# A change to a kernel

A Trainium2 kernel in raw Bass. Each change is traced through the code before it is run; then its result is given, and at the end why.

## The kernel

This version passes the check below.

~~~python
from contextlib import ExitStack
import concourse.bass as bass
from concourse import mybir
F32 = mybir.dt.float32
I32 = mybir.dt.int32
ALU = mybir.AluOpType
ACT = mybir.ActivationFunctionType
def build_tower(nc, dense, ids, tables, w_top1, b_top1, w_top2, b_top2, w_top3, w1, b1, w2, b2, out, gram_rows):
    B, DC = dense.shape
    NF = len(tables)
    K = tables[0].shape[1]
    H = w1.shape[0]
    N1, N2 = w_top1.shape[1], w_top2.shape[1]
    P = 128
    Q = P // K
    BT = P // Q
    UB = BT // 2
    TILES = B // P
    C1, C2 = N1 // P, N2 // P
    GA, GT = 8, 10
    T0 = 2 * GA
    assert NF == 2 * GA + GT and K == 32 and H == P
    def n_pairs(n):
        return n * (n + 1) // 2
    R_AA, R_UU = 0, n_pairs(GA)
    R_TT = 2 * n_pairs(GA)
    R_ONE = R_TT + n_pairs(GT)
    R1 = R_ONE + 1
    assert R1 == P
    N_AU = GA * GA
    R2 = N_AU + T0
    RS = R1 + R2
    L1, L2 = 1 + NF, GT + 1
    QS = NF + 2
    X_T = R1
    X_AU = X_T + T0 * GT
    RW = X_AU + N_AU
    NC2 = GT // 2
    NV = NF + NC2
    G0 = 7 * T0
    G1 = N_AU + 3 * T0
    assert RW <= 512 and 2 * N_AU == P and (GT - 7) * T0 == G1 - N_AU
    WA, WT = GA // 2 - 1, GT // 2 - 1
    S_U = GA + WA
    S_T = 2 * S_U
    SLOTS = S_T + GT + WT
    UNITS = 4
    with ExitStack() as ctx:
        def sb(name, shape, dt=F32):
            return ctx.enter_context(nc.sbuf_tensor(name, shape, dt))
        def ps(name):
            return ctx.enter_context(nc.psum_tensor(name, [P, 512], F32))
        def sem(name):
            return ctx.enter_context(nc.semaphore(name))
        early = sb("early", [P, NF * NF + 2 * NF * H])
        w1_raw = early[:, 0:NF * NF]
        w2_raw = early[:, NF * NF:NF * NF + NF * H]
        w2_t = early[:, NF * NF + NF * H:]
        m1 = early[:, 0:L1 * P]
        m2 = early[:, L1 * P:(L1 + NC2) * P]
        ms = early[:, (L1 + NC2) * P:(L1 + NC2 + GT) * P]
        assert (L1 + NC2 + GT) * P <= NF * NF + 2 * NF * H
        pairs = sb("pairs", [P, UNITS, UB, RS])
        block_e = sb("block_e", [P, UNITS, UB, Q, QS])
        cin = sb("cin", [P, NF * RW])[:]
        cross = sb("cross", [P, GT * N_AU])[:]
        w1_sym = sb("w1_sym", [P, RW])[:]
        gw_rows = sb("gw_rows", [P, G0 + G1])[:]
        cubic_w = sb("cubic_w", [P, NV, H])
        gram_w = sb("gram_w", [P, 3, H])
        gram = sb("gram", [P, 2, P])
        rows_e = sb("rows_e", [P, 2, NF * K])
        emb_t = sb("emb_t", [P, SLOTS, BT])
        wt1 = sb("wt1", [P, 3, N1])
        wt2 = sb("wt2", [P, C1, N2])
        wt3 = sb("wt3", [P, C2])
        dense_rows = sb("dense_rows", [P, TILES, DC])
        dense_t = sb("dense_t", [P, B])
        z_sb = sb("z_sb", [P, 2, P])
        h1_sb = sb("h1_sb", [P, C1, P])
        h2_sb = sb("h2_sb", [P, C2, P])
        y_all = sb("y_all", [1, B])
        ids_all = sb("ids_all", [P, TILES, NF], I32)
        ident = sb("ident", [P, P])
        bias1 = sb("bias1", [P, C1])
        bias2 = sb("bias2", [P, C2])
        bias_in = sb("bias_in", [P, 2])
        bias_z = sb("bias_z", [P, 1])
        ring = [ps(f"ring{i}") for i in range(4)]
        z2_bank, z1_bank = ps("z2_bank"), ps("z1_bank")
        h2_bank = ps("h2_bank")
        emb_p = ps("emb_p")
        def view(base, off, *dims):
            return bass.AP(base.tensor, base.offset + off, [list(base.ap[0])] + [list(d) for d in dims])
        pairs_flat = [pairs[:, u].rearrange("p b r -> p (b r)") for u in range(UNITS)]
        block_flat = [block_e[:, u].rearrange("p b q f -> p (b q f)") for u in range(UNITS)]
        emb = emb_t[:].rearrange("p s b -> p (s b)")
        ids_in, w1_in, w2_in, b_in = sem("ids_in"), sem("w1_in"), sem("w2_in"), sem("b_in")
        dense_in, mlp_in = sem("dense_in"), sem("mlp_in")
        gathered = [[sem(f"gathered_{part}{slot}") for part in ("au", "t")] for slot in range(2)]
        gram_out, gram_in, y_out = sem("gram_out"), sem("gram_in"), sem("y_out")
        ident0, ident_ready = sem("ident0"), sem("ident_ready")
        zeroed, init_ready, padded = sem("zeroed"), sem("init_ready"), sem("padded")
        w1_ready, gw_ready, bias_ready = sem("w1_ready"), sem("gw_ready"), sem("bias_ready")
        fold1, fold2 = sem("fold1"), sem("fold2")
        emb_ready, pairs_ready = sem("emb_ready"), sem("pairs_ready")
        ring_full, z_full, h2_full, y_full = sem("ring_full"), sem("z_full"), sem("h2_full"), sem("y_full")
        drained, diag_ready = sem("drained"), sem("diag_ready")
        z_ready, h2_ready, y_ready = sem("z_ready"), sem("h2_ready"), sem("y_ready")
        F_DENSE = 0
        F_W2T = F_DENSE + 2
        F_GW = F_W2T + -(-NF // 4)
        F_CIN = F_GW + 1
        F_M0 = F_CIN + NF
        HALF = 6
        F_CW = F_M0 + 2 * HALF
        F_T1 = F_CW + -(-NV // 4)
        PER_TILE = 2 * HALF + C1
        def half_fill(k, h):
            if k == 0:
                return F_M0 + h * HALF
            first = F_T1 + (k - 1) * PER_TILE
            return first + C1 + h * HALF if k == TILES - 1 else first + h * (HALF + C1)
        def layer1_fill(k):
            return F_T1 + k * PER_TILE + (HALF if k < TILES - 2 else 0)
        def half_end(k, h):
            return half_fill(k, h) + HALF
        PLAN = [(1, 0, 4), (1, 4, 4), (2, 0, 8), (1, 8, 4), (1, 12, 4), (2, 8, 8)]
        assert len(PLAN) == HALF
        EMB_AU, EMB = 5, 8
        MADE_AU, MADE_H0, MADE = 14, 20, 26
        N_INIT = Q + 1
        N_W1, N_GW = 21, 3
        N_FOLD1, N_FOLD2 = 35, 31
        WARM_UP = 24
        def rotations(n, d):
            if d == 0:
                return [(0, n, 0)]
            if 2 * d == n:
                return [(0, d, 0)]
            return [(0, n - d, 0), (n - d, d, n)]
        def batch(k):
            return slice(k * P, (k + 1) * P)
        def diagonal(source, at, u, h, q, c0, n):
            lanes = slice(q * K, (q + 1) * K)
            return (view(block_flat[u][lanes], q * QS + 1 + c0, [Q * QS, UB], [1, n]),
                    view(source[lanes], at * BT + h * UB, [1, UB], [BT, n]))
        block = ctx.enter_context(nc.Block())
        @block.sync
        def _(sp):
            sp.dma_start(ids_all[:], ids.rearrange("(t p) f -> p t f", p=P)).then_inc(ids_in, 16)
            sp.dma_start(w1_raw, w1.rearrange("h i j -> h (i j)")).then_inc(w1_in, 16)
            sp.dma_start(w2_raw, w2.rearrange("h i l -> h (i l)")).then_inc(w2_in, 16)
            sp.dma_start(bias_in[:, 0:1], b1.rearrange("(h a) -> h a", a=1)).then_inc(b_in, 16)
            sp.dma_start(bias_in[:, 1:2], b2.rearrange("(h a) -> h a", a=1)).then_inc(b_in, 16)
            sp.dma_start(wt1[:, 0:2, :], w_top1[0:2 * P, :].rearrange("(c p) n -> p c n", p=P)).then_inc(mlp_in, 16)
            sp.wait_ge(padded, 2)
            sp.dma_start(wt1[0:DC, 2, :], w_top1[2 * P:2 * P + DC, :]).then_inc(mlp_in, 16)
            sp.dma_start(wt2[:], w_top2.rearrange("(c p) n -> p c n", p=P)).then_inc(mlp_in, 16)
            with nc.allow_non_contiguous_dma(reason="small vectors onto the partitions"):
                sp.dma_start(wt3[:], w_top3.rearrange("(c p) a -> p (c a)", p=P)).then_inc(mlp_in, 16)
                sp.dma_start(bias1[:], b_top1.rearrange("(c p) -> p c", p=P)).then_inc(mlp_in, 16)
                sp.dma_start(bias2[:], b_top2.rearrange("(c p) -> p c", p=P)).then_inc(mlp_in, 16)
            rows = gram_rows.rearrange("i l b -> (i l) b")
            singles = rows[0:GT * T0, :].rearrange("(t s) b -> s t b", s=T0)
            for k in range(TILES):
                sp.wait_ge(drained, half_end(k, 1))
                sp.dma_start(singles, ms[N_AU:R2].rearrange("p (t b) -> p t b", b=P)).then_inc(gram_out, 16)
                sp.wait_ge(gram_out, k * 16 + 16)
                sp.dma_start(gram[0:G0, 0, :], rows[0:G0, :]).then_inc(gram_in, 16)
                sp.dma_start(gram[N_AU:G1, 1, :], rows[G0:GT * T0, :]).then_inc(gram_in, 16)
            sp.wait_ge(y_ready, TILES)
            sp.dma_start(out.rearrange("b a -> a b"), y_all[:]).then_inc(y_out, 16)
            sp.wait_ge(y_out, 16)
        @block.gpsimd
        def _(pool):
            nc.gpsimd.memset(ident[:], 0.0).then_inc(ident0, 1)
            pool.wait_ge(ident0, 1)
            nc.gpsimd.affine_select(out=ident[:], in_=ident[:], pattern=[[-1, P]], compare_op=ALU.not_equal,
                                    fill=1.0, base=0, channel_multiplier=1).then_inc(ident_ready, 1)
            pool.wait_ge(ids_in, 16)
            for k in range(TILES):
                for f in range(NF):
                    if k >= 2 and f == 0:
                        pool.wait_ge(emb_ready, (k - 2) * EMB + EMB_AU)
                    if k >= 2 and f == T0:
                        pool.wait_ge(emb_ready, (k - 2) * EMB + EMB)
                    nc.gpsimd.indirect_dma_start(
                        out=rows_e[:, k % 2, f * K:(f + 1) * K], out_offset=None, in_=tables[f],
                        in_offset=bass.IndirectOffsetOnAxis(ap=ids_all[:, k, f:f + 1], axis=0),
                    ).then_inc(gathered[k % 2][0 if f < T0 else 1], 16)
        @block.vector
        def _(dve):
            def add(dst, a, b, signal):
                nc.vector.tensor_tensor(dst, a, b, ALU.add).then_inc(signal, 1)
            def copy(dst, src, signal):
                nc.vector.tensor_copy(dst, src).then_inc(signal, 1)
            nc.vector.memset(wt1[:, 2, :], 0.0).then_inc(padded, 1)
            nc.vector.memset(dense_t[:], 0.0).then_inc(padded, 1)
            for u in range(UNITS):
                nc.vector.memset(block_e[:, u], 0.0).then_inc(zeroed, 1)
            dve.wait_ge(zeroed, UNITS)
            blocks = block_e[:].rearrange("p u b q f -> p (u b q f)")
            for q in range(Q):
                nc.vector.memset(view(blocks[q * K:(q + 1) * K], q * QS, [Q * QS, UNITS * UB], [QS - 1, 2]),
                                 1.0).then_inc(init_ready, 1)
            all_pairs = pairs[:].rearrange("p u b r -> p (u b r)")
            nc.vector.memset(view(all_pairs, R_ONE, [RS, UNITS * UB]), 1.0).then_inc(init_ready, 1)
            dve.wait_ge(w1_in, 16)
            dve.wait_ge(b_in, 32)
            for groups, n, f0, at in ((2, GA, 0, R_AA), (1, GT, T0, R_TT)):
                own, step = [GA * (NF + 1), groups], [n_pairs(n), groups]
                copy(view(w1_sym, at, step, [1, n]), view(w1_raw, f0 * (NF + 1), own, [NF + 1, n]), w1_ready)
                for d in range(1, n // 2 + 1):
                    for i, m, wrap in rotations(n, d):
                        a, b = f0 + i, f0 + i + d - wrap
                        add(view(w1_sym, at + d * n + i, step, [1, m]),
                            view(w1_raw, a * NF + b, own, [NF + 1, m]),
                            view(w1_raw, b * NF + a, own, [NF + 1, m]), w1_ready)
            copy(view(w1_sym, R_ONE, [1, 1]), bias_in[:, 0:1], w1_ready)
            add(view(w1_sym, X_T, [GT, T0], [1, GT]), view(w1_raw, T0, [NF, T0], [1, GT]),
                view(w1_raw, T0 * NF, [1, T0], [NF, GT]), w1_ready)
            add(view(w1_sym, X_AU, [GA, GA], [1, GA]), view(w1_raw, GA, [NF, GA], [1, GA]),
                view(w1_raw, GA * NF, [1, GA], [NF, GA]), w1_ready)
            nc.vector.tensor_scalar(bias_z[:], bias_in[:, 1:2], float(K), None, ALU.mult).then_inc(bias_ready, 1)
            dve.wait_ge(w1_ready, N_W1)
            copy(view(gw_rows, 0, [T0, 7], [1, T0]), view(w1_sym, X_T, [1, 7], [GT, T0]), gw_ready)
            copy(view(gw_rows, G0, [1, N_AU]), view(w1_sym, X_AU, [1, N_AU]), gw_ready)
            copy(view(gw_rows, G0 + N_AU, [T0, GT - 7], [1, T0]),
                 view(w1_sym, X_T + 7, [1, GT - 7], [GT, T0]), gw_ready)
            folds = [(R_AA, GA, 0, 2, T0, GT, X_T, GT, 1),
                     (R_AA, GA, 0, 1, GA, GA, X_AU, GA, 1),
                     (R_UU, GA, GA, 1, 0, GA, X_AU, 1, GA),
                     (R_TT, GT, T0, 1, 0, T0, X_T, 1, GT)]
            def fold(term, signal):
                for row, n, f0, groups, l0, nl, x0, xi, xl in folds:
                    for d in range(term, n // 2 + 1):
                        for i, m, wrap in rotations(n, d):
                            j = i + d - wrap
                            of, with_ = (i, j) if term == 0 else (j, i)
                            dst = view(cin, l0 * RW + row + d * n + i, [n_pairs(n), groups], [RW, nl], [1, m])
                            src = view(cin, (f0 + of) * RW + x0 + with_ * xi,
                                       [GA * (RW + xi), groups], [xl, nl], [RW + xi, m])
                            add(dst, dst, src, signal)
                cells = view(cross, 0, [N_AU, GT], [GA, GA], [1, GA])
                if term == 0:
                    add(cells, view(cin, T0 * RW + X_AU, [RW, GT], [GA, GA], [1, GA]),
                        view(cin, GA * RW + X_T, [1, GT], [GT, GA], [RW, GA]), signal)
                else:
                    add(cells, cells, view(cin, X_T + GA * GT, [1, GT], [RW, GA], [GT, GA]), signal)
            def transposed(k, dst, f, n):
                nc.vector.transpose(dst, rows_e[:, k % 2, f * K:(f + n) * K]).then_inc(emb_ready, 1)
            def slots(s, n):
                return view(emb, s * BT, [1, n * BT])
            def product(u, at, a, b, *dims):
                dst = view(pairs_flat[u], at, [RS, UB], *[[d, n] for d, _, _, n in dims])
                in0 = view(emb_p[:], a, [1, UB], *[[x * BT, n] for _, x, _, n in dims])
                in1 = view(emb, b, [1, UB], *[[y * BT, n] for _, _, y, n in dims])
                nc.vector.tensor_tensor(dst, in0, in1, ALU.mult).then_inc(pairs_ready, 1)
            def make_au(k):
                dve.wait_ge(gathered[k % 2][0], (k // 2 + 1) * 16 * T0)
                if k:
                    dve.wait_ge(pairs_ready, k * MADE)
                    dve.wait_ge(diag_ready, k * Q)
                transposed(k, slots(0, GA), 0, GA)
                transposed(k, slots(S_U, GA), GA, GA)
                transposed(k, emb_p[:, 0:T0 * BT], 0, T0)
                transposed(k, slots(GA, WA), 0, WA)
                transposed(k, slots(S_U + GA, WA), GA, WA)
                dve.wait_ge(emb_ready, k * EMB + EMB_AU)
                for h in range(2):
                    u = k % 2 * 2 + h
                    if k >= 2:
                        dve.wait_ge(ring_full, half_end(k - 2, h))
                    for g, (row, slot) in enumerate(((R_AA, 0), (R_UU, S_U))):
                        product(u, row, g * GA * BT + h * UB, slot * BT + h * UB, (GA, 0, 1, GA // 2), (1, 1, 1, GA))
                    dst = view(pairs_flat[u], R_AA + GA // 2 * GA, [RS, UB], [n_pairs(GA), 2], [1, GA // 2])
                    nc.vector.tensor_tensor(
                        dst, view(emb_p[:], h * UB, [1, UB], [GA * BT, 2], [BT, GA // 2]),
                        view(emb, GA // 2 * BT + h * UB, [1, UB], [S_U * BT, 2], [BT, GA // 2]),
                        ALU.mult).then_inc(pairs_ready, 1)
                    product(u, R1, h * UB, S_U * BT + h * UB, (GA, 1, 0, GA), (1, 0, 1, GA))
                    copy(view(pairs_flat[u], R1 + N_AU, [RS, UB], [1, T0]),
                         view(emb_p[:], h * UB, [1, UB], [BT, T0]), pairs_ready)
                for q in range(Q):
                    copy(*diagonal(emb_p, 0, k % 2 * 2 + 1, 1, q, 0, T0), pairs_ready)
            def make_t(k):
                dve.wait_ge(gathered[k % 2][1], (k // 2 + 1) * 16 * GT)
                transposed(k, slots(S_T, GT), T0, GT)
                transposed(k, slots(S_T + GT, WT), T0, WT)
                dve.wait_ge(pairs_ready, k * MADE + MADE_AU)
                transposed(k, emb_p[:, 0:GT * BT], T0, GT)
                dve.wait_ge(emb_ready, k * EMB + EMB)
                for h in range(2):
                    u = k % 2 * 2 + h
                    product(u, R_TT, h * UB, S_T * BT + h * UB, (GT, 0, 1, GT // 2), (1, 1, 1, GT))
                    half = GT // 2
                    product(u, R_TT + half * GT, h * UB, (S_T + half) * BT + h * UB, (1, 1, 1, half))
                    for q in range(Q):
                        copy(*diagonal(emb_p, 0, u, h, q, T0, GT), pairs_ready)
            dve.wait_ge(init_ready, N_INIT)
            make_au(0)
            dve.wait_ge(drained, F_M0)
            fold(0, fold1)
            make_t(0)
            dve.wait_ge(fold1, N_FOLD1)
            fold(1, fold2)
            for k in range(1, TILES):
                make_au(k)
                make_t(k)
        @block.tensor
        def _(pe):
            pe.wait_ge(ident_ready, 1)
            for _ in range(WARM_UP):
                nc.tensor.matmul(ring[3][:, 0:P], ident[:], ident[:], start=True, stop=True)
            pe.wait_ge(dense_in, 16)
            for c in range(2):
                for t in range(4):
                    mm = nc.tensor.transpose(ring[c][0:DC, t * P:(t + 1) * P], dense_rows[:, c * 4 + t, :], ident[:])
                mm.then_inc(ring_full, 1)
            def ring_bank(n):
                if n >= 4:
                    pe.wait_ge(drained, n - 3)
                return ring[n % 4]
            pe.wait_ge(w2_in, 16)
            w2v = w2_raw.rearrange("h (i l) -> h i l", l=NF)
            for n in range(F_W2T, F_GW):
                bank = ring_bank(n)
                for c, f in enumerate(range((n - F_W2T) * 4, min((n - F_W2T) * 4 + 4, NF))):
                    mm = nc.tensor.transpose(bank[:, c * H:(c + 1) * H], w2v[:, :, f], ident[:])
                mm.then_inc(ring_full, 1)
            pe.wait_ge(gw_ready, N_GW)
            bank = ring_bank(F_GW)
            nc.tensor.transpose(bank[:, 0:H], w1_sym[:, 0:R1], ident[:])
            nc.tensor.transpose(bank[0:G0, H:2 * H], gw_rows[:, 0:G0], ident[:])
            nc.tensor.transpose(bank[0:G1, 2 * H:3 * H], gw_rows[:, G0:G0 + G1], ident[:]).then_inc(ring_full, 1)
            pe.wait_ge(drained, F_GW)
            for f in range(NF):
                bank = ring_bank(F_CIN + f)
                nc.tensor.matmul(bank[:, 0:RW], w2_t[:, f * H:(f + 1) * H], w1_sym,
                                 start=True, stop=True).then_inc(ring_full, 1)
            def moments(k, h):
                u = k % 2 * 2 + h
                if h == 0:
                    pe.wait_ge(diag_ready, k * Q + Q)
                pe.wait_ge(pairs_ready, k * MADE + (MADE, MADE_H0)[h == 0])
                for s, (stationary, b0, nb) in enumerate(PLAN):
                    bank = ring_bank(half_fill(k, h) + s)
                    r0, rows, f0, cols = (0, R1, 0, L1) if stationary == 1 else (R1, R2, 1 + T0, L2)
                    for b in range(b0, b0 + nb):
                        to = (b - b0) * Q * cols
                        mm = nc.tensor.matmul(bank[0:rows, to:to + Q * cols], pairs[:, u, b, r0:r0 + rows],
                                              view(block_flat[u], b * Q * QS + f0, [QS, Q], [1, cols]),
                                              start=True, stop=True)
                    mm.then_inc(ring_full, 1)
            def cubic_weights():
                pe.wait_ge(fold2, N_FOLD2)
                for n in range(F_CW, F_T1):
                    bank = ring_bank(n)
                    for c, v in enumerate(range((n - F_CW) * 4, min((n - F_CW) * 4 + 4, NV))):
                        rows = cin[:, v * RW:v * RW + R1] if v < NF else cross[:, (v - NF) * P:(v - NF + 1) * P]
                        mm = nc.tensor.transpose(bank[:, c * H:(c + 1) * H], rows, ident[:])
                    mm.then_inc(ring_full, 1)
            def sums(k):
                pe.wait_ge(drained, F_T1 if k == 0 else half_end(k, 1))
                for v in range(NV):
                    rhs = m1[:, (1 + v) * P:(2 + v) * P] if v < NF else m2[:, (v - NF) * P:(v - NF + 1) * P]
                    mm = nc.tensor.matmul(z2_bank[:, 0:P], cubic_w[:, v, :], rhs, start=(v == 0), stop=(v == NV - 1))
                mm.then_inc(z_full, 1)
                nc.tensor.matmul(z1_bank[:, 0:P], gram_w[:, 0, :], m1[:, 0:P], start=True, stop=False)
                pe.wait_ge(gram_in, k * 32 + 32)
                nc.tensor.matmul(z1_bank[:, 0:P], gram_w[0:G0, 1, :], gram[0:G0, 0, :], start=False, stop=False)
                nc.tensor.matmul(z1_bank[:, 0:P], gram_w[0:G1, 2, :], gram[0:G1, 1, :],
                                 start=False, stop=True).then_inc(z_full, 1)
            def layer1(k):
                for m in range(C1):
                    bank = ring_bank(layer1_fill(k) + m)
                    cols = slice(m * P, (m + 1) * P)
                    nc.tensor.matmul(bank[:, 0:P], wt1[:, 2, cols], dense_t[:, batch(k)], start=True, stop=False)
                    pe.wait_ge(z_ready, k * 2 + 1)
                    nc.tensor.matmul(bank[:, 0:P], wt1[:, 1, cols], z_sb[:, 1, :], start=False, stop=False)
                    pe.wait_ge(z_ready, k * 2 + 2)
                    nc.tensor.matmul(bank[:, 0:P], wt1[:, 0, cols], z_sb[:, 0, :],
                                     start=False, stop=True).then_inc(ring_full, 1)
            def layer2(k):
                for m in range(C2):
                    for c in range(C1):
                        if m == 0:
                            pe.wait_ge(drained, layer1_fill(k) + c + 1)
                        mm = nc.tensor.matmul(h2_bank[:, m * P:(m + 1) * P], wt2[:, c, m * P:(m + 1) * P],
                                              h1_sb[:, c, :], start=(c == 0), stop=(c == C1 - 1))
                mm.then_inc(h2_full, 1)
            def layer3(k):
                pe.wait_ge(h2_ready, k * C2 + C2)
                for c in range(C2):
                    mm = nc.tensor.matmul(h2_bank[0:1, C2 * P:(C2 + 1) * P], wt3[:, c:c + 1], h2_sb[:, c, :],
                                          start=(c == 0), stop=(c == C2 - 1))
                mm.then_inc(y_full, 1)
            pe.wait_ge(init_ready, N_INIT)
            moments(0, 0)
            moments(0, 1)
            cubic_weights()
            sums(0)
            pe.wait_ge(mlp_in, 16 * 6)
            for k in range(1, TILES - 1):
                moments(k, 0)
                layer1(k - 1)
                moments(k, 1)
                layer2(k - 1)
                sums(k)
                layer3(k - 1)
            for k in (TILES - 2, TILES - 1):
                if k == TILES - 1:
                    moments(k, 0)
                    moments(k, 1)
                    sums(k)
                layer1(k)
                layer2(k)
                layer3(k)
        @block.scalar
        def _(act):
            act.dma_start(dense_rows[:], dense.rearrange("(t p) c -> p t c", p=P)).then_inc(dense_in, 16)
            def drain(n, dst, rows, cols):
                act.wait_ge(ring_full, n + 1)
                nc.scalar.activation(dst, ring[n % 4][0:rows, 0:cols], ACT.Copy).then_inc(drained, 1)
            act.wait_ge(padded, 2)
            for c in range(2):
                drain(F_DENSE + c, dense_t[0:DC, c * 4 * P:(c + 1) * 4 * P], DC, 4 * P)
            for n in range(F_W2T, F_GW):
                at = (n - F_W2T) * 4 * H
                cols = min(4 * H, NF * H - at)
                drain(n, w2_t[:, at:at + cols], P, cols)
            act.wait_ge(ring_full, F_GW + 1)
            nc.scalar.activation(gram_w[:, 0, :], ring[F_GW % 4][:, 0:H], ACT.Copy)
            nc.scalar.activation(gram_w[0:G0, 1:3, :].rearrange("p c h -> p (c h)"), ring[F_GW % 4][0:G0, H:3 * H],
                                 ACT.Copy).then_inc(drained, 1)
            for f in range(NF):
                drain(F_CIN + f, cin[:, f * RW:(f + 1) * RW], P, RW)
            def first_diagonal(k):
                act.wait_ge(emb_ready, k * EMB + 2)
                for q in range(Q):
                    lanes = slice(q * K, (q + 1) * K)
                    nc.scalar.activation(
                        view(block_flat[k % 2 * 2][lanes], q * QS + 1, [Q * QS, UB], [GA, 2], [1, GA]),
                        view(emb[lanes], 0, [1, UB], [S_U * BT, 2], [BT, GA]), ACT.Copy).then_inc(diag_ready, 1)
            def moments(k, h):
                for s, (stationary, b0, nb) in enumerate(PLAN):
                    n = half_fill(k, h) + s
                    bank = ring[n % 4]
                    act.wait_ge(ring_full, n + 1)
                    at = h * UB + b0
                    to, blocks = [BT, Q], [1, nb]
                    if stationary == 1:
                        nc.scalar.activation(view(m1, at, to, [P, L1], blocks),
                                             view(bank[:], 0, [L1, Q], [1, L1], [Q * L1, nb]),
                                             ACT.Copy).then_inc(drained, 1)
                        continue
                    low = slice(0, N_AU)
                    for odd in range(2):
                        nc.scalar.activation(view(m2[odd * N_AU:(odd + 1) * N_AU], at, to, [P, NC2], blocks),
                                             view(bank[low], odd, [L2, Q], [2, NC2], [Q * L2, nb]), ACT.Copy)
                    nc.scalar.activation(view(gram[low].rearrange("p c b -> p (c b)"), P + at, to, blocks),
                                         view(bank[low], GT, [L2, Q], [Q * L2, nb]), ACT.Copy)
                    nc.scalar.activation(view(ms[N_AU:R2], at, to, [P, GT], blocks),
                                         view(bank[N_AU:R2], 0, [L2, Q], [1, GT], [Q * L2, nb]),
                                         ACT.Copy).then_inc(drained, 1)
            def sums(k):
                act.wait_ge(z_full, k * 2 + 1)
                nc.scalar.activation(z_sb[:, 1, :], z2_bank[:, 0:P], ACT.Identity, bias=bias_z[:]).then_inc(z_ready, 1)
                act.wait_ge(z_full, k * 2 + 2)
                nc.scalar.activation(z_sb[:, 0, :], z1_bank[:, 0:P], ACT.Copy).then_inc(z_ready, 1)
            def layer1(k):
                for m in range(C1):
                    n = layer1_fill(k) + m
                    act.wait_ge(ring_full, n + 1)
                    nc.scalar.activation(h1_sb[:, m, :], ring[n % 4][:, 0:P], ACT.Relu,
                                         bias=bias1[:, m:m + 1]).then_inc(drained, 1)
            def layer2(k):
                act.wait_ge(h2_full, k + 1)
                for m in range(C2):
                    nc.scalar.activation(h2_sb[:, m, :], h2_bank[:, m * P:(m + 1) * P], ACT.Relu,
                                         bias=bias2[:, m:m + 1]).then_inc(h2_ready, 1)
            def layer3(k):
                act.wait_ge(y_full, k + 1)
                nc.scalar.activation(y_all[:, batch(k)], h2_bank[0:1, C2 * P:(C2 + 1) * P],
                                     ACT.Copy).then_inc(y_ready, 1)
            act.wait_ge(init_ready, N_INIT)
            first_diagonal(0)
            moments(0, 0)
            moments(0, 1)
            cw = cubic_w[:].rearrange("p v h -> p (v h)")
            for n in range(F_CW, F_T1):
                at = (n - F_CW) * 4 * H
                cols = min(4 * H, NV * H - at)
                drain(n, cw[:, at:at + cols], P, cols)
            act.wait_ge(bias_ready, 1)
            act.wait_ge(mlp_in, 16 * 6)
            for k in range(1, TILES - 1):
                first_diagonal(k)
                sums(k - 1)
                if k >= 2:
                    layer3(k - 2)
                moments(k, 0)
                layer1(k - 1)
                moments(k, 1)
                layer2(k - 1)
            first_diagonal(TILES - 1)
            for k in (TILES - 2, TILES - 1):
                sums(k)
                if k == TILES - 2:
                    layer3(k - 1)
                layer1(k)
                layer2(k)
                layer3(k)
                if k == TILES - 2:
                    moments(k + 1, 0)
                    moments(k + 1, 1)
_TABLES = [f"tbl_{f}" for f in range(26)]
_INS = ["dense_ctx", "ids"] + _TABLES + ["W_top1", "b_top1", "W_top2", "b_top2", "W_top3",
                                         "L0_rec_W1", "L0_rec_b1", "L0_rec_W2", "L0_rec_b2"]
def kernel(**inputs):
    import numpy as _np
    import concourse.bacc as _bacc
    from concourse import mybir as _mybir
    from concourse.bass_utils import run_bass_kernel_spmd as _run
    nc = _bacc.Bacc("TRN2", target_bir_lowering=False, num_devices=1)
    arrays, aps = {}, {}
    for name in _INS:
        a = _np.ascontiguousarray(inputs[name])
        arrays[f"in_{name}_dram"] = a
        aps[name] = nc.dram_tensor(f"in_{name}_dram", a.shape, _mybir.dt.from_np(a.dtype), kind="ExternalInput").ap()
    out = nc.dram_tensor("out_0_dram", (inputs["dense_ctx"].shape[0], 1), _mybir.dt.float32, kind="ExternalOutput").ap()
    gram_rows = nc.dram_tensor("gram_rows", (13, 26, 128), _mybir.dt.float32, kind="Internal").ap()
    build_tower(nc, aps["dense_ctx"], aps["ids"], [aps[t] for t in _TABLES], aps["W_top1"], aps["b_top1"],
                aps["W_top2"], aps["b_top2"], aps["W_top3"], aps["L0_rec_W1"], aps["L0_rec_b1"],
                aps["L0_rec_W2"], aps["L0_rec_b2"], out, gram_rows)
    r = _run(nc, [arrays], core_ids=[0])
    return r.results[0]["out_0_dram"]
~~~

## The check

Each version is built for the chip and then run in the instruction-level simulator with its race detector on. The run must end, and the outputs must be finite and agree with the reference within bounds. A version can fail by a data race, a semaphore race, a deadlock, NaN or inf, wrong values, a read of memory that it has not written, or a refusal by the build. The simulator fills memory that was never written with NaN and refuses most reads of bytes that still belong to an earlier tile.

## Change 1, to the kernel above

~~~diff
--- before.py
+++ after.py
@@ -3,8 +3,10 @@
 from concourse import mybir
 F32 = mybir.dt.float32
 I32 = mybir.dt.int32
+BF16 = mybir.dt.bfloat16
 ALU = mybir.AluOpType
 ACT = mybir.ActivationFunctionType
+AXIS = mybir.AxisListType
 def build_tower(nc, dense, ids, tables, w_top1, b_top1, w_top2, b_top2, w_top3, w1, b1, w2, b2, out, gram_rows):
     B, DC = dense.shape
     NF = len(tables)
@@ -20,6 +22,12 @@
     GA, GT = 8, 10
     T0 = 2 * GA
     assert NF == 2 * GA + GT and K == 32 and H == P
+    RUNS = [(17, 1), (21, 3)]
+    PICKED = [f + 2 * i for f, n in RUNS for i in range(n)]
+    NX, CH, PARTS = len(PICKED), 8, 3
+    XP = tables[PICKED[0]].shape[0] // CH
+    assert all(tables[f].shape[0] == XP * CH for f in PICKED) and XP <= P
+    GATHERED_T = [f for f in range(T0, NF) if f not in PICKED]
     def n_pairs(n):
         return n * (n + 1) // 2
     R_AA, R_UU = 0, n_pairs(GA)
@@ -52,17 +60,31 @@
             return ctx.enter_context(nc.psum_tensor(name, [P, 512], F32))
         def sem(name):
             return ctx.enter_context(nc.semaphore(name))
-        early = sb("early", [P, NF * NF + 2 * NF * H])
+        early = sb("early", [P, (1 + NF + GT // 2 + GT) * P + NX * CH * P // 2])
         w1_raw = early[:, 0:NF * NF]
         w2_raw = early[:, NF * NF:NF * NF + NF * H]
-        w2_t = early[:, NF * NF + NF * H:]
+        w2_t = early[:, NF * NF + NF * H:NF * NF + 2 * NF * H]
         m1 = early[:, 0:L1 * P]
         m2 = early[:, L1 * P:(L1 + NC2) * P]
         ms = early[:, (L1 + NC2) * P:(L1 + NC2 + GT) * P]
-        assert (L1 + NC2 + GT) * P <= NF * NF + 2 * NF * H
+        hot_at = (L1 + NC2 + GT) * P
+        hot_rest = early[0:XP, hot_at:hot_at + NX * CH * P // 2].bitcast(BF16)
+        assert hot_at + NX * CH * P // 2 >= NF * NF + 2 * NF * H
         pairs = sb("pairs", [P, UNITS, UB, RS])
+        odd = pairs[:, UNITS // 2:].rearrange("p u b r -> p (u b r)")
+        raw, left = odd[0:XP, 0:NX * CH * K], odd[0:XP, NX * CH * K:2 * NX * CH * K]
+        ids_first = odd[0:XP, 2 * NX * CH * K:2 * NX * CH * K + 2 * NX * P]
+        hot_first_at = 2 * NX * CH * K + 2 * NX * P
+        hot_first = odd[0:XP, hot_first_at:hot_first_at + NX * CH * P // 2].bitcast(BF16)
+        assert hot_first_at + NX * CH * P // 2 <= UNITS // 2 * UB * RS
+        parts = sb("parts", [XP, NX * CH, PARTS * K], BF16)
+        row_i = sb("row_i", [XP, CH], I32)
+        row_f = sb("row_f", [XP, CH])
+        ids_f = sb("ids_f", [P, NX, TILES])
+        ids_t = sb("ids_t", [NX * TILES, P])
         block_e = sb("block_e", [P, UNITS, UB, Q, QS])
         cin = sb("cin", [P, NF * RW])[:]
+        ids_rest = cin[0:XP, 0:(TILES - 2) * NX * P]
         cross = sb("cross", [P, GT * N_AU])[:]
         w1_sym = sb("w1_sym", [P, RW])[:]
         gw_rows = sb("gw_rows", [P, G0 + G1])[:]
@@ -79,7 +101,7 @@
         z_sb = sb("z_sb", [P, 2, P])
         h1_sb = sb("h1_sb", [P, C1, P])
         h2_sb = sb("h2_sb", [P, C2, P])
-        y_all = sb("y_all", [1, B])
+        y_sb = sb("y_sb", [1, 2, P])
         ids_all = sb("ids_all", [P, TILES, NF], I32)
         ident = sb("ident", [P, P])
         bias1 = sb("bias1", [P, C1])
@@ -87,7 +109,8 @@
         bias_in = sb("bias_in", [P, 2])
         bias_z = sb("bias_z", [P, 1])
         ring = [ps(f"ring{i}") for i in range(4)]
-        z2_bank, z1_bank = ps("z2_bank"), ps("z1_bank")
+        z_bank, hot_p = ps("z_bank"), ps("hot_p")
+        z2_bank, z1_bank = z_bank[:, 0:P], z_bank[:, P:2 * P]
         h2_bank = ps("h2_bank")
         emb_p = ps("emb_p")
         def view(base, off, *dims):
@@ -97,17 +120,23 @@
         emb = emb_t[:].rearrange("p s b -> p (s b)")
         ids_in, w1_in, w2_in, b_in = sem("ids_in"), sem("w1_in"), sem("w2_in"), sem("b_in")
         dense_in, mlp_in = sem("dense_in"), sem("mlp_in")
+        raw_in, ids_out = sem("raw_in"), sem("ids_out")
+        ids_spread = [sem(f"ids_spread{k}") for k in range(TILES)]
         gathered = [[sem(f"gathered_{part}{slot}") for part in ("au", "t")] for slot in range(2)]
-        gram_out, gram_in, y_out = sem("gram_out"), sem("gram_in"), sem("y_out")
-        ident0, ident_ready = sem("ident0"), sem("ident_ready")
+        gram_out, gram_in = sem("gram_out"), sem("gram_in")
+        y_out = [sem(f"y_out{slot}") for slot in range(2)]
+        ident0, ident_ready, row_ready = sem("ident0"), sem("ident_ready"), sem("row_ready")
         zeroed, init_ready, padded = sem("zeroed"), sem("init_ready"), sem("padded")
         w1_ready, gw_ready, bias_ready = sem("w1_ready"), sem("gw_ready"), sem("bias_ready")
         fold1, fold2 = sem("fold1"), sem("fold2")
         emb_ready, pairs_ready = sem("emb_ready"), sem("pairs_ready")
+        consts, split, hot_ready, picked = sem("consts"), sem("split"), sem("hot_ready"), sem("picked")
         ring_full, z_full, h2_full, y_full = sem("ring_full"), sem("z_full"), sem("h2_full"), sem("y_full")
+        hot_full = sem("hot_full")
         drained, diag_ready = sem("drained"), sem("diag_ready")
         z_ready, h2_ready, y_ready = sem("z_ready"), sem("h2_ready"), sem("y_ready")
-        F_DENSE = 0
+        F_IDS = 0
+        F_DENSE = F_IDS + 1
         F_W2T = F_DENSE + 2
         F_GW = F_W2T + -(-NF // 4)
         F_CIN = F_GW + 1
@@ -130,9 +159,11 @@
         EMB_AU, EMB = 5, 8
         MADE_AU, MADE_H0, MADE = 14, 20, 26
         N_INIT = Q + 1
+        N_CONSTS = 1 + len(RUNS)
         N_W1, N_GW = 21, 3
         N_FOLD1, N_FOLD2 = 35, 31
-        WARM_UP = 24
+        WARM_UP = (8, 14)
+        N_SPLIT, N_RUNS = 5, len(RUNS)
         def rotations(n, d):
             if d == 0:
                 return [(0, n, 0)]
@@ -161,26 +192,48 @@
                 sp.dma_start(wt3[:], w_top3.rearrange("(c p) a -> p (c a)", p=P)).then_inc(mlp_in, 16)
                 sp.dma_start(bias1[:], b_top1.rearrange("(c p) -> p c", p=P)).then_inc(mlp_in, 16)
                 sp.dma_start(bias2[:], b_top2.rearrange("(c p) -> p c", p=P)).then_inc(mlp_in, 16)
+            for x, f in enumerate(PICKED):
+                sp.dma_start(raw[:, x * CH * K:(x + 1) * CH * K],
+                             tables[f].rearrange("(p c) k -> p (c k)", c=CH)).then_inc(raw_in, 16)
             rows = gram_rows.rearrange("i l b -> (i l) b")
+            ids_rows = rows[GT * T0:GT * T0 + NX * TILES, :]
+            sp.wait_ge(drained, F_IDS + 1)
+            sp.dma_start(ids_rows, ids_t[:]).then_inc(ids_out, 16)
+            sp.wait_ge(ids_out, 16)
+            def spread_ids(k, dst):
+                src = bass.AP(ids_rows.tensor, ids_rows.offset + k * P, [[0, XP], [TILES * P, NX], [1, P]])
+                sp.dma_start(dst.rearrange("p (x s) -> p x s", s=P), src).then_inc(ids_spread[k], 16)
+            for k in range(2):
+                spread_ids(k, ids_first[:, k * NX * P:(k + 1) * NX * P])
             singles = rows[0:GT * T0, :].rearrange("(t s) b -> s t b", s=T0)
+            def store(k):
+                sp.wait_ge(y_ready, k + 1)
+                sp.dma_start(out[batch(k), :].rearrange("b a -> a b"), y_sb[:, k % 2, :]).then_inc(y_out[k % 2], 16)
             for k in range(TILES):
                 sp.wait_ge(drained, half_end(k, 1))
                 sp.dma_start(singles, ms[N_AU:R2].rearrange("p (t b) -> p t b", b=P)).then_inc(gram_out, 16)
                 sp.wait_ge(gram_out, k * 16 + 16)
                 sp.dma_start(gram[0:G0, 0, :], rows[0:G0, :]).then_inc(gram_in, 16)
                 sp.dma_start(gram[N_AU:G1, 1, :], rows[G0:GT * T0, :]).then_inc(gram_in, 16)
-            sp.wait_ge(y_ready, TILES)
-            sp.dma_start(out.rearrange("b a -> a b"), y_all[:]).then_inc(y_out, 16)
-            sp.wait_ge(y_out, 16)
+                if k == 0:
+                    sp.wait_ge(drained, F_T1)
+                    for j in range(2, TILES):
+                        spread_ids(j, ids_rest[:, (j - 2) * NX * P:(j - 1) * NX * P])
+                if k:
+                    store(k - 1)
+            store(TILES - 1)
+            for slot in range(2):
+                sp.wait_ge(y_out[slot], TILES // 2 * 16)
         @block.gpsimd
         def _(pool):
             nc.gpsimd.memset(ident[:], 0.0).then_inc(ident0, 1)
             pool.wait_ge(ident0, 1)
             nc.gpsimd.affine_select(out=ident[:], in_=ident[:], pattern=[[-1, P]], compare_op=ALU.not_equal,
                                     fill=1.0, base=0, channel_multiplier=1).then_inc(ident_ready, 1)
+            nc.gpsimd.iota(row_i[:], pattern=[[1, CH]], base=0, channel_multiplier=CH).then_inc(row_ready, 1)
             pool.wait_ge(ids_in, 16)
             for k in range(TILES):
-                for f in range(NF):
+                for f in [*range(T0), *GATHERED_T]:
                     if k >= 2 and f == 0:
                         pool.wait_ge(emb_ready, (k - 2) * EMB + EMB_AU)
                     if k >= 2 and f == T0:
@@ -199,13 +252,25 @@
             nc.vector.memset(dense_t[:], 0.0).then_inc(padded, 1)
             for u in range(UNITS):
                 nc.vector.memset(block_e[:, u], 0.0).then_inc(zeroed, 1)
+                if u == 0:
+                    dve.wait_ge(ids_in, 16)
+                    x = 0
+                    for f, n in RUNS:
+                        copy(ids_f[:, x:x + n, :], view(ids_all[:].rearrange("p t f -> p (t f)"), f, [2, n], [NF, TILES]),
+                             consts)
+                        x += n
+                    dve.wait_ge(row_ready, 1)
+                    copy(row_f[:], row_i[:], consts)
             dve.wait_ge(zeroed, UNITS)
             blocks = block_e[:].rearrange("p u b q f -> p (u b q f)")
             for q in range(Q):
                 nc.vector.memset(view(blocks[q * K:(q + 1) * K], q * QS, [Q * QS, UNITS * UB], [QS - 1, 2]),
                                  1.0).then_inc(init_ready, 1)
             all_pairs = pairs[:].rearrange("p u b r -> p (u b r)")
-            nc.vector.memset(view(all_pairs, R_ONE, [RS, UNITS * UB]), 1.0).then_inc(init_ready, 1)
+            def ones_row(tile):
+                at = tile * 2 * UB * RS + R_ONE
+                nc.vector.memset(view(all_pairs, at, [RS, 2 * UB]), 1.0).then_inc(init_ready, 1)
+            ones_row(0)
             dve.wait_ge(w1_in, 16)
             dve.wait_ge(b_in, 32)
             for groups, n, f0, at in ((2, GA, 0, R_AA), (1, GT, T0, R_TT)):
@@ -248,6 +313,38 @@
                         view(cin, GA * RW + X_T, [1, GT], [GT, GA], [RW, GA]), signal)
                 else:
                     add(cells, cells, view(cin, X_T + GA * GT, [1, GT], [RW, GA], [GT, GA]), signal)
+            def part(j):
+                return parts[:, :, j * K:(j + 1) * K]
+            def split_tables():
+                dve.wait_ge(raw_in, NX * 16)
+                values, rest = (t.rearrange("p (c k) -> p c k", k=K) for t in (raw, left))
+                copy(part(0), values, split)
+                dve.wait_ge(split, 1)
+                nc.vector.tensor_tensor(rest, values, part(0), ALU.subtract).then_inc(split, 1)
+                dve.wait_ge(split, 2)
+                copy(part(1), rest, split)
+                dve.wait_ge(split, 3)
+                nc.vector.tensor_tensor(values, rest, part(1), ALU.subtract).then_inc(split, 1)
+                dve.wait_ge(split, 4)
+                copy(part(2), values, split)
+            def one_hot(k):
+                dve.wait_ge(ids_spread[k], 16)
+                if k == 0:
+                    dve.wait_ge(consts, N_CONSTS)
+                src, j = (ids_first, k) if k < 2 else (ids_rest, k - 2)
+                dst = hot_rest if k else hot_first
+                for c in range(CH):
+                    nc.vector.tensor_scalar(dst[:, c * NX * P:(c + 1) * NX * P], src[:, j * NX * P:(j + 1) * NX * P],
+                                            row_f[:, c:c + 1], None, ALU.is_equal).then_inc(hot_ready, 1)
+            def add_parts(k):
+                dve.wait_ge(hot_full, k + 1)
+                x = 0
+                for f, n in RUNS:
+                    nc.vector.tensor_reduce(
+                        view(rows_e[:, k % 2, :], f * K, [2 * K, n], [1, K]),
+                        view(hot_p[:], x * PARTS * K, [PARTS * K, n], [1, K], [K, PARTS]),
+                        AXIS.X, ALU.add).then_inc(picked, 1)
+                    x += n
             def transposed(k, dst, f, n):
                 nc.vector.transpose(dst, rows_e[:, k % 2, f * K:(f + n) * K]).then_inc(emb_ready, 1)
             def slots(s, n):
@@ -285,7 +382,8 @@
                 for q in range(Q):
                     copy(*diagonal(emb_p, 0, k % 2 * 2 + 1, 1, q, 0, T0), pairs_ready)
             def make_t(k):
-                dve.wait_ge(gathered[k % 2][1], (k // 2 + 1) * 16 * GT)
+                dve.wait_ge(gathered[k % 2][1], (k // 2 + 1) * 16 * len(GATHERED_T))
+                dve.wait_ge(picked, (k + 1) * N_RUNS)
                 transposed(k, slots(S_T, GT), T0, GT)
                 transposed(k, slots(S_T + GT, WT), T0, WT)
                 dve.wait_ge(pairs_ready, k * MADE + MADE_AU)
@@ -299,24 +397,37 @@
                     for q in range(Q):
                         copy(*diagonal(emb_p, 0, u, h, q, T0, GT), pairs_ready)
             dve.wait_ge(init_ready, N_INIT)
+            split_tables()
+            one_hot(0)
             make_au(0)
             dve.wait_ge(drained, F_M0)
             fold(0, fold1)
+            add_parts(0)
             make_t(0)
             dve.wait_ge(fold1, N_FOLD1)
             fold(1, fold2)
             for k in range(1, TILES):
+                one_hot(k)
+                if k == 1:
+                    ones_row(1)
                 make_au(k)
+                add_parts(k)
                 make_t(k)
         @block.tensor
         def _(pe):
             pe.wait_ge(ident_ready, 1)
-            for _ in range(WARM_UP):
+            for _ in range(WARM_UP[0]):
+                nc.tensor.matmul(ring[3][:, 0:P], ident[:], ident[:], start=True, stop=True)
+            pe.wait_ge(consts, N_CONSTS)
+            nc.tensor.transpose(ring[F_IDS][0:NX * TILES, 0:P], ids_f[:].rearrange("p x t -> p (x t)"),
+                                ident[:]).then_inc(ring_full, 1)
+            for _ in range(WARM_UP[1]):
                 nc.tensor.matmul(ring[3][:, 0:P], ident[:], ident[:], start=True, stop=True)
             pe.wait_ge(dense_in, 16)
             for c in range(2):
                 for t in range(4):
-                    mm = nc.tensor.transpose(ring[c][0:DC, t * P:(t + 1) * P], dense_rows[:, c * 4 + t, :], ident[:])
+                    mm = nc.tensor.transpose(ring[F_DENSE + c][0:DC, t * P:(t + 1) * P], dense_rows[:, c * 4 + t, :],
+                                             ident[:])
                 mm.then_inc(ring_full, 1)
             def ring_bank(n):
                 if n >= 4:
@@ -339,6 +450,19 @@
                 bank = ring_bank(F_CIN + f)
                 nc.tensor.matmul(bank[:, 0:RW], w2_t[:, f * H:(f + 1) * H], w1_sym,
                                  start=True, stop=True).then_inc(ring_full, 1)
+            def pick_rows(k):
+                if k == 0:
+                    pe.wait_ge(split, N_SPLIT)
+                pe.wait_ge(hot_ready, (k + 1) * CH)
+                if k:
+                    pe.wait_ge(picked, k * N_RUNS)
+                hot = hot_rest if k else hot_first
+                for x in range(NX):
+                    for c in range(CH):
+                        mm = nc.tensor.matmul(hot_p[:, x * PARTS * K:(x + 1) * PARTS * K],
+                                              hot[:, (c * NX + x) * P:(c * NX + x + 1) * P], parts[:, x * CH + c, :],
+                                              start=(c == 0), stop=(c == CH - 1))
+                mm.then_inc(hot_full, 1)
             def moments(k, h):
                 u = k % 2 * 2 + h
                 if h == 0:
@@ -366,7 +490,6 @@
                 for v in range(NV):
                     rhs = m1[:, (1 + v) * P:(2 + v) * P] if v < NF else m2[:, (v - NF) * P:(v - NF + 1) * P]
                     mm = nc.tensor.matmul(z2_bank[:, 0:P], cubic_w[:, v, :], rhs, start=(v == 0), stop=(v == NV - 1))
-                mm.then_inc(z_full, 1)
                 nc.tensor.matmul(z1_bank[:, 0:P], gram_w[:, 0, :], m1[:, 0:P], start=True, stop=False)
                 pe.wait_ge(gram_in, k * 32 + 32)
                 nc.tensor.matmul(z1_bank[:, 0:P], gram_w[0:G0, 1, :], gram[0:G0, 0, :], start=False, stop=False)
@@ -396,17 +519,21 @@
                     mm = nc.tensor.matmul(h2_bank[0:1, C2 * P:(C2 + 1) * P], wt3[:, c:c + 1], h2_sb[:, c, :],
                                           start=(c == 0), stop=(c == C2 - 1))
                 mm.then_inc(y_full, 1)
+            pick_rows(0)
             pe.wait_ge(init_ready, N_INIT)
             moments(0, 0)
             moments(0, 1)
             cubic_weights()
             sums(0)
+            pick_rows(1)
+            pe.wait_ge(init_ready, N_INIT + 1)
             pe.wait_ge(mlp_in, 16 * 6)
             for k in range(1, TILES - 1):
                 moments(k, 0)
                 layer1(k - 1)
                 moments(k, 1)
                 layer2(k - 1)
+                pick_rows(k + 1)
                 sums(k)
                 layer3(k - 1)
             for k in (TILES - 2, TILES - 1):
@@ -423,6 +550,7 @@
             def drain(n, dst, rows, cols):
                 act.wait_ge(ring_full, n + 1)
                 nc.scalar.activation(dst, ring[n % 4][0:rows, 0:cols], ACT.Copy).then_inc(drained, 1)
+            drain(F_IDS, ids_t[:], NX * TILES, P)
             act.wait_ge(padded, 2)
             for c in range(2):
                 drain(F_DENSE + c, dense_t[0:DC, c * 4 * P:(c + 1) * 4 * P], DC, 4 * P)
@@ -465,9 +593,8 @@
                                          view(bank[N_AU:R2], 0, [L2, Q], [1, GT], [Q * L2, nb]),
                                          ACT.Copy).then_inc(drained, 1)
             def sums(k):
-                act.wait_ge(z_full, k * 2 + 1)
+                act.wait_ge(z_full, k + 1)
                 nc.scalar.activation(z_sb[:, 1, :], z2_bank[:, 0:P], ACT.Identity, bias=bias_z[:]).then_inc(z_ready, 1)
-                act.wait_ge(z_full, k * 2 + 2)
                 nc.scalar.activation(z_sb[:, 0, :], z1_bank[:, 0:P], ACT.Copy).then_inc(z_ready, 1)
             def layer1(k):
                 for m in range(C1):
@@ -482,7 +609,9 @@
                                          bias=bias2[:, m:m + 1]).then_inc(h2_ready, 1)
             def layer3(k):
                 act.wait_ge(y_full, k + 1)
-                nc.scalar.activation(y_all[:, batch(k)], h2_bank[0:1, C2 * P:(C2 + 1) * P],
+                if k >= 2:
+                    act.wait_ge(y_out[k % 2], k // 2 * 16)
+                nc.scalar.activation(y_sb[:, k % 2, :], h2_bank[0:1, C2 * P:(C2 + 1) * P],
                                      ACT.Copy).then_inc(y_ready, 1)
             act.wait_ge(init_ready, N_INIT)
             first_diagonal(0)
~~~

### Trace

1. The diff in order.
 - Constants: RUNS gives PICKED = 17, 21, 23, 25; NX=4, CH=8, PARTS=3; XP = rows/8; GATHERED_T = 18, 19, 20, 22, 24, 16 (six).
 - SBUF: `early` resized with `hot_rest` at its tail; `raw`, `left`, `ids_first`, `hot_first` alias units 2-3 of `pairs`; `ids_rest` aliases `cin`; new parts, row_i, row_f, ids_f, ids_t; y_sb with two slots.
 - PSUM: z1 and z2 share `z_bank`; `hot_p` is new.
 - Semaphores: raw_in, ids_out, ids_spread[k], y_out[2], consts, split, hot_ready, picked, hot_full, row_ready; z_full is incremented once per tile.
 - Queues: SP loads tables, spreads ids and stores y per tile; Pool adds iota; DVE adds one_hot, split and add_parts; PE adds an ids transpose and pick_rows; ACT drains F_IDS.

2. Sizes. L1=27, GT=10, NC2=5, NF=26, H=128. early = (1+26+5+10)*128 + 4*8*128/2 = 5376+2048 = 7424 words. hot_at = 42*128 = 5376. The assert needs 7424 >= 676+6656 = 7332, which holds. w2_t ends at 7332, so `hot_rest` (5376..7424) overlaps w2_t (4004..7332). R1 = 36+36+55+1 = 128, R2 = 80, RS = 208; UB = BT/2 = 16; one unit is 3328 words and two are 6656. raw 0..1024, left 1024..2048, ids_first 2048..3072, hot_first 3072..5120: all fit. ids_rest for TILES=8 (dense loads t = 0..7) is 6*512 = 3072 words; cin has 26*RW with RW = 128+160+64 = 352, so 9152.

3. Space per partition. Words: early 7424, pairs 13312, block_e 4*16*4*28 = 7168, cin 9152, cross 640, w1_sym 352, gw_rows 112+112 = 224, cubic_w 31*128 = 3968, gram_w 384, gram 256, rows_e 1664, emb_t. With WA=3, WT=4, S_U=11, S_T=22, SLOTS=36, emb_t is 1152. Subtotal 45696. parts is 32*96 bf16 = 1536 words; row_i and row_f 16, ids_f 32, ids_t 128; dense_t 1024; y_sb 256 in place of y_all 1024; z_sb 256, ident 128, ids_all 208. N1 and N2 are not printed as numbers; h2_bank needs (C2+1)*128 <= 512, so C2 <= 3. These total about 49280 words, 197 KB. The limit is about 208 KiB = 212,992 bytes, leaving about 15.9 KB for wt1 (3*N1), wt2 (C1*N2), h1, h2 and dense_rows (8*DC). With N1=512, N2=256, DC=64: 1536+1024+512+256+512 = 3840 words, 15,360 bytes. The change from the passing version: early +7424-7332 = +92, parts 1536, row 16, ids_f 32, ids_t 128, y -768; net +1036 words = 4144 bytes. The sum is close, and the exact dimensions are left out, so no refusal can be asserted. PSUM: four ring banks, z_bank, hot_p, h2_bank, emb_p, eight in all.

4. Ring numbering. F_IDS=0, F_DENSE=1..2, F_W2T=3..9 (7 fills), F_GW=10, F_CIN=11..36, F_M0=37. Does warm-up in ring[3] clash? Fill 3 is by PE itself, in order, and `ring_bank(3)` needs no wait. The ids transpose writes ring[0][0:32, 0:128]; dense writes ring[1] and ring[2]. ACT drains 0, then 1, 2, then on. Fill 4 waits drained>=1. `pe.wait_ge(drained, F_GW)` = 10 covers fills 0..9, so w2_t is complete. gram_w has two ACT instructions before one increment, in order on ACT. The count closes.

5. ids path. consts = 1+2 = 3: two copies int32 to fp32 and row_f. Source view offset f, [2,n],[26,8] matches ids_f[:, x:x+n, :]. Transpose of [128,32] gives rows x*8+t. SP stores these to gram rows 160..191 (gram_rows has 338). spread_ids reads offset k*P with x step 8*128, s step 1: row x*8+k, correct. `ids_first` per k is 512 words, laid out (x s). Does SP waiting on drained>=1 block something PE or DVE needs? w1, w2, biases and MLP loads precede it; the dense load is on ACT; padded precedes zeroed on DVE. It closes.

6. Who initialises the aliases in `pairs`? ones_row(0) covers at 0..2*16*208, units 0-1 only, so units 2-3 are untouched until DMA. N_INIT=Q+1=5: four block memsets and ones_row(0). ones_row(1) makes 6, matching PE's N_INIT+1 before moments(1). Before ones_row(1) overwrites odd, raw and left must be dead (split, DVE; waits cover steps 1-4), ids_first read by one_hot(1) just before, and hot_first read by PE in pick_rows(0).

7. Same-engine ordering on DVE: does ones_row(1) write ids_first while one_hot(1) still reads it? It follows directly; the words at R_ONE of every row land in odd offsets 127+208j, including 2048..3072. The engine starts the next op after the previous drains, so a later write does not overtake an earlier read; the passing code likewise writes emb_p in make_t after reads, but with `pairs_ready` waits. For PE: add_parts(0) waited hot_full>=1, so hot_first is consumed. raw's last read, copy part 2, precedes on DVE far earlier. A write after read on an in-order engine is ordered by that start rule.

8. hot_rest and its lifetimes. one_hot(1) writes early[5376..7424], overlapping w2_t that PE reads in F_CIN matmuls. DVE had waited drained>=F_M0=37 before fold, so all CIN fills are drained and w2_t reads are done. m1, m2, ms end at 5376, so no overlap. ids_rest in cin: SP waits drained>=F_T1, which means cubic transposes (readers of cin) are drained; those followed fold2. `spread_ids(2..7)` after that is safe; one_hot(2) waits ids_spread[2]>=16. With k>=2, DVE's one_hot(k) overwrites hot_rest read by pick_rows(k-1): add_parts(k-1) waited hot_full>=k. Closed.

9. Is hot_p safe? pick_rows(k) waits picked>=k*2, so add_parts(k-1) has read it. hot_p columns 4*96 = 384; groups per x are sequential, each with start clearing the bank's bits while previous regions are complete, so data stays. `mm` of the final x increments hot_full after in-order completion.

10. z_bank sharing. Group z2 ends before z1 starts, so start=True on z1 clears only bits. Can ACT read z2 while PE writes z1 in the same bank? The z_full increment sits only after z1, and ACT waits k+1. Next sums(k+1) writes z_bank: PE ran layer1(k) with `z_ready, k*2+2` before it? In the loop layer1(k-1) precedes sums(k), and in the tail layer1(6) follows sums(6); for k=7, sums(7) comes after layer1(6). Closed. z2_bank[:, 0:P] on an AP slice is legal.

11. rows_e picks. add_parts(k) writes slot k%2 columns f*32 for 17; then 21, 23, 25. Prior reader transposes of tile k-2 are DVE, and make_t(k-2) waited emb_ready. Neighbour gathers write other columns. GATHERED_T count: T0=16..25 minus four leaves 16, 18, 19, 20, 22, 24: six. f==T0=16 is in it, so Pool's second wait remains. Threshold len*16 per slot use matches. Reduce reads hot_p [n],[K],[K-strided PARTS]: output [n,K], axes agree.

12. bf16 matmul: hot 0/1 and parts are bf16 with fp32 accumulation; three parts carry 24 bits. Index: row_f = 8p+c, raw layout (p c), consistent. hot slice (c*4+x)*128. split_tables reads parts after waits; `values` is rewritten in step 4 after its step-2 read completed.

13. Deadlock test. pick_rows(k+1) sits after layer2(k-1), before sums(k). Its hot_ready needs DVE one_hot(k+1), after make_t(k), whose make_au(k) waits ring_full half_end(k-2). Those are earlier on PE. ids_spread[k+1] for k+1>=2 needs drained>=F_T1, and SP's loop at k=0 first waits half_end(0,1) and gram_out. PE sums(0) needs gram_in 32, issued before the spread. store(k-1) comes after tile k's gram loads; y_ready(k) needs layer3(k-1), which for k up to 6 comes after sums(k) on PE, which needs gram_in(k), already issued. ACT layer3(k) waits y_out[k%2] from store(k-2), which SP issues after tile k-1's gram loads; those need half_end(k-1,1), earlier. For k=6, ACT layer3(6) precedes moments(7) and needs store(4) only, issued in iteration 5. Closed.

14. Does the race detector see `ids_rest` writes versus make readers? fold2 wait by PE then F_T1 drain orders them. DRAM ids rows 160+ do not meet gram rows 0..159. hot_first against raw: disjoint. PE's hot_first read is followed by make_au(2..3) product writes to units 2-3 only after add_parts. ACT first_diagonal touches block_e, not pairs. y_out: two stores per slot are serialised by ACT's wait; final 4*16=64.

15. Weighing. The riskiest new accesses are the aliases in `pairs` and `early`; `dve.wait_ge(hot_full, k + 1)` and `dve.wait_ge(drained, F_M0)` close them. The tight SBUF total and the DVE write after read of ids_first remain mild doubts. A pass is forecast.

Verdict before the run: it passes the check (chance of passing: 77 in 100).

### Result

The version failed with a data race.

~~~text
RaceCondition: Single-core race (core 0)
WRITE(pairs) without proper synchronization with prior op READ(pairs) which is DVE instruction #162, but this WRITE is only synchronized with DVE instructions through #111.
Prior Instruction I-874 : DVE TensorScalarPtr out=[dt.bfloat16@early_set+14336:[[14848, 125], [1, 512]]] in=[dt.float32@pairs_set+9216:[[13312, 125], [1, 512]], dt.float32@row_f_set+7:[[8, 125], [1, 1]]] op0=AluOpType.is_equal reverse0=False op1=AluOpType.bypass reverse1=False apply_transpose=False is_tensor_scalar_addr=False is_scalar_tensor_tensor=False is_tensor_tensor_scan=False negate_second_output=False  update:S[hot_ready]++1
Current Instruction I-875 : DVE Memset out=[dt.float32@pairs_set+6783:[[13312, 128], [208, 32]]] mode=Const constant=1065353216  update:S[init_ready]++1
~~~

## Trying a fix

The prior op, DVE instruction #162, is the last `tensor_scalar` of `one_hot(1)`: `row_f` column 7, source `pairs` from 9216, that is, 6656 + 2560, the second half of `ids_first`, 512 words. The current op is the memset of `ones_row(1)`, 32 words from 6783 in steps of 208. Offsets 9279 and 9487 fall inside the words read. The DVE's waits reach only through #111, and nothing after `one_hot(1)` waits for its `hot_ready` increments. Step 7 saw the overlap but took queue order for synchronization. The added call `ones_row(1)` set it off. The repair makes DVE wait for all `2 * CH` increments before that memset; this also covers the products of `make_au(1)`, which overwrite the same units. Moving the call behind those products would leave them exposed. The other reuses of scratch checked have waits.

~~~diff
--- before.py
+++ after.py
@@ -410,4 +410,5 @@
                 one_hot(k)
                 if k == 1:
+                    dve.wait_ge(hot_ready, 2 * CH)
                     ones_row(1)
                 make_au(k)
~~~

`one_hot(0)` and `one_hot(1)` each give eight increments, so 16 is reached exactly when #162 has finished, and no later one-hot can run before the wait. The increments precede the wait on the same queue and need nothing behind it, so no deadlock arises, and no space or count changes. The memset and the products of tile 1 are then ordered. What remains is a second fault in later tiles that this stop hid; the waits on `picked`, `hot_full` and `y_out` appear to close. Chance of passing: 86 in 100.

The patched version passed the check.

The run confirms that 16 increments order the reads of `ids_first` before the memset; it was not run on a chip. The patch cures the fault by making the memset wait until the last one-hots have finished. Two claims are false. "nothing after `one_hot(1)` waits": PE's `pick_rows(1)` does. "would leave them exposed": the `emb_ready` wait in `make_au(1)` follows its later-queued transposes, so `ones_row(1)` after `make_au(1)` is another place, untested.

## Why change 1 failed

The checker demands a wait or an explicit drain even between two VectorE instructions whose accesses conflict, as these two do. Counting back over `one_hot(1)` (8), `fold(1)` (31) and the last 12 instructions of `make_t(0)`, its bound is likely the third transpose there, covered by `dve.wait_ge(emb_ready, k * EMB + EMB)`. A further wait on `split` is therefore likely not needed: those reads are older.

Chip harm is unclear. By the Trainium skill's VectorE model this memset is not held, so it may start early, but the page measures stale reads after writes, not a write overtaking a read.

The passing kernel had one memset of `pairs`, before any reader, and no alias in `pairs`.

The trace in hindsight. Step 7 visited the very pair, then closed it with "The engine starts the next op after the previous drains, so a later write does not overtake an earlier read". That took the DRAIN as an ordering. The Trainium skill's VectorE page says that the DRAIN is not a data-visibility fence and that "A next op that is not held starts earlier"; a memset has no input, and its output starts in the same quadrant as the one before.

The printed code showed the need too. `split_tables` waits on `split` between consecutive DVE instructions, and `make_t` waits on `pairs_ready` before it rewrites `emb_p`. Step 7 noted the second and drew nothing from it. No wait on `hot_ready` stood in the DVE block at all.

Step 6 makes the same error: it asked that `ids_first` be dead and accepted that `one_hot(1)` came "just before". Step 15 then listed this write only as a mild doubt, and took `dve.wait_ge(hot_full, k + 1)` to close the aliases in `pairs`, although that wait in `add_parts(0)` comes before `one_hot(1)` reads `ids_first`. Step 14 names `make_au(2..3)` as the writers of units 2-3, but `u = k % 2 * 2 + h` gives those units to the odd tiles, so the first is `make_au(1)`; that slip did not cause the failure. The space doubt of step 3 holds no fault: the patched version has the same buffers and builds.

To carry over. When a change reuses a buffer under a second name, look for a semaphore wait before the first write under the other name that covers the last read under the first, through the reader's own increment or, for a compute reader, through that of a later compute instruction of the reader's engine. Look for it even if both are consecutive instructions of VectorE; queue order did not satisfy this checker.
